# A change to a kernel

A Trainium2 kernel in Tile for eight cores. Each change is traced through the code before it is run; then its result is given, and at the end why.

## The inputs

From the reference program:

~~~python
kernel_name = 'mk_prb_d1_jaxref_r4_78d7f6'
_drawn_inputs = setup_float32
def setup_float32(seed: int=0):
    np.random.seed(seed)
    _w = jnp.asarray
    def _L0_attn_setup():
        import jax, jax.numpy as jnp
        import numpy as np
        D_MODEL = 256
        D_STATE = 16
        D_CONV = 4
        EXPAND = 2
        D_INNER = D_MODEL * EXPAND
        B_SZ = 2
        SEQ = 1024
        key = jax.random.key(0)
        ks = jax.random.split(key, 11)
        rn = lambda i, shape, scale=1.0: jax.random.normal(ks[i], shape, jnp.float32) * scale
        return {'x': rn(0, (B_SZ, SEQ, D_MODEL)), 'W_in': rn(1, (D_MODEL, D_INNER), D_MODEL ** (-0.5)), 'b_in': rn(2, (D_INNER,), 0.01), 'conv_w': rn(3, (D_INNER, 1, D_CONV), 0.1), 'conv_b': rn(4, (D_INNER,), 0.01), 'A': rn(5, (D_STATE, D_STATE), 0.1), 'Bp': rn(6, (D_STATE,)), 'Cp': rn(7, (D_STATE,)), 'Dp': rn(8, (1,)), 'W_out': rn(9, (D_INNER, D_MODEL), D_INNER ** (-0.5)), 'b_out': rn(10, (D_MODEL,), 0.01)}
    _L0_attn_in = _L0_attn_setup()
    def _L0_ffn_setup():
        import jax, jax.numpy as jnp
        import numpy as np
        NUM_HEADS = 16
        TOP_K = 2
        key = jax.random.key(0)
        ks = jax.random.split(key, 5)
        B, S, D, E = (4, 512, 256, 8)
        scale = 0.02
        return {'x': jax.random.normal(ks[0], (B, S, D), dtype=jnp.float32), 'W_qkv': jax.random.normal(ks[1], (D, 3 * D), dtype=jnp.float32) * scale, 'b_qkv': jnp.zeros((3 * D,), dtype=jnp.float32), 'W_gate': jax.random.normal(ks[2], (D, E), dtype=jnp.float32) * scale, 'b_gate': jnp.zeros((E,), dtype=jnp.float32), 'W_experts': jax.random.normal(ks[3], (E, D, D), dtype=jnp.float32) * scale, 'b_experts': jnp.zeros((E, D), dtype=jnp.float32)}
    _L0_ffn_in = _L0_ffn_setup()
    _d = {'L0_attn_x': _L0_attn_in['x'], 'L0_attn_W_in': _L0_attn_in['W_in'], 'L0_attn_b_in': _L0_attn_in['b_in'], 'L0_attn_conv_w': _L0_attn_in['conv_w'], 'L0_attn_conv_b': _L0_attn_in['conv_b'], 'L0_attn_A': _L0_attn_in['A'], 'L0_attn_Bp': _L0_attn_in['Bp'], 'L0_attn_Cp': _L0_attn_in['Cp'], 'L0_attn_Dp': _L0_attn_in['Dp'], 'L0_attn_W_out': _L0_attn_in['W_out'], 'L0_attn_b_out': _L0_attn_in['b_out'], 'L0_ffn_W_qkv': _L0_ffn_in['W_qkv'], 'L0_ffn_b_qkv': _L0_ffn_in['b_qkv'], 'L0_ffn_W_gate': _L0_ffn_in['W_gate'], 'L0_ffn_b_gate': _L0_ffn_in['b_gate'], 'L0_ffn_W_experts': _L0_ffn_in['W_experts'], 'L0_ffn_b_experts': _L0_ffn_in['b_experts']}
    _x0 = _d['L0_attn_x']
    _d['L0_attn_x'] = jax.random.normal(jax.random.fold_in(jax.random.key(0), 1), (8, 512, 256), dtype=_x0.dtype)
    del _x0
    return _d
def setup_float32(seed=0):
    import zlib
    import numpy as np
    out = dict(_drawn_inputs(seed))
    spreads = {'L0_ffn_b_qkv': (0.0, 0.1),
     'L0_ffn_b_gate': (0.0, 0.273),
     'L0_ffn_b_experts': (0.0, 0.361)}
    factors = {'L0_attn_b_in': 8.0, 'L0_attn_b_out': 6.082, 'L0_ffn_W_qkv': 4.433}
    for name, (base, spread) in spreads.items():
        noise = np.random.default_rng([zlib.crc32(name.encode()), seed]).standard_normal(out[name].shape)
        drawn = base * np.exp(spread * noise) if base else spread * noise
        out[name] = jnp.asarray(drawn.astype(out[name].dtype))
    for name, factor in factors.items():
        out[name] = (out[name] * factor).astype(out[name].dtype)
    return out
def setup_inputs():
    return {k: jnp.asarray(v).astype(jnp.bfloat16) for k, v in setup_float32(0).items()}
~~~

## The kernel

This version passes the check below.

~~~python
import concourse.bass as bass
import concourse.tile as tile
from concourse import mybir
from concourse.libnrt import PhysicalAddress, get_dma_mask_from_physical, logical_to_physical_core_id
BF = mybir.dt.bfloat16
F32 = mybir.dt.float32
ALU = mybir.AluOpType
AF = mybir.ActivationFunctionType
AX = mybir.AxisListType
ENG = mybir.EngineType
ALL = ("core_a", "core_b", "hbm")
def input_shard_spec():
    return {"L0_attn_x": (ALL, None, None)}
def kernel(tc: tile.TileContext, ins: dict, outs: list) -> None:
    nc = tc.nc
    with (
        tc.sbuf_pool(name="const", bufs=1) as cp,
        tc.sbuf_pool(name="work", bufs=2) as wp,
        tc.sbuf_pool(name="pt", bufs=64) as ptp,
        tc.psum_pool(name="sc", bufs=5) as scp,
        tc.psum_pool(name="mm", bufs=1) as mmp,
    ):
        with tc.manual_schedule(engines={ENG.PE, ENG.Activation, ENG.DVE, ENG.Pool, ENG.SP}):
            o_sb, every = _body(tc, nc, ins, cp, wp, ptp, scp, mmp)
            _gather(tc, nc, outs[0], o_sb, every)
def _gather(tc, nc, out, o_sb, every):
    ts = bass.ts
    with tc.collective(replica_groups=[list(range(8))], shared_outs=[e[:] for e in every], sems=4) as cc:
        for arm in tc.SwitchCoreId([ENG.Pool, ENG.SP], n=128):
            rank = arm.logical % 8
            base = arm.logical - rank
            dst = PhysicalAddress.from_phys(logical_to_physical_core_id(base))
            if rank == 0:
                cc.wait_entry_barrier(synchronizes=[e[:] for e in every])
                total = 0
                for r in range(1, 8):
                    m = get_dma_mask_from_physical(logical_to_physical_core_id(base + r), dst.phys)
                    total += bin(m).count("1")
                for s in range(4):
                    nc.sync.dma_start(out=out[0, ts(s, 128), :], in_=o_sb[s][:])
                    cc.wait_inc(cc.sems[s], total, acquire=[every[s][:]])
                    nc.sync.dma_start(out=out[1:8, ts(s, 128), :].rearrange("r p d -> p r d"), in_=every[s][:])
            else:
                mask = get_dma_mask_from_physical(int(arm) % 128, dst.phys)
                for s in range(4):
                    cc.remote_dma(every[s][:, rank - 1, :], o_sb[s][:], remote_sem=cc.sems[s],
                                  pid=dst.pnc, routing_id=dst.rid, dma_engine_mask=mask)
GUARD = 65536.0
POOL_CONV = (0,)
class _Stage:
    def __init__(self, name, engs, fn, deps, alloc, free, prio, bonus, lag):
        self.name, self.engs, self.fn, self.deps = name, engs, fn, deps
        self.alloc, self.free, self.prio, self.bonus, self.lag = alloc, free, prio, bonus, lag
    def run(self):
        self.fn(self.eng, self.bank)
def _order(stages, clock, banks, filler=None):
    clock, banks = dict(clock), dict(banks)
    lat = 0.12
    done, order, todo = {}, [], list(stages)
    holder = {h: b for b, h in banks.items() if isinstance(h, str)}
    while todo:
        best = None
        for t in todo:
            if any(d not in done for d in t.deps):
                continue
            bank, ready = None, 0.0
            if t.alloc:
                free = [(at, b) for b, at in banks.items() if not isinstance(at, str)]
                if not free:
                    continue
                ready, bank = min(free)
            for eng, cost in t.engs.items():
                at = max([clock[eng], ready] + [done[d][0] + (lat if done[d][1] != eng else 0.06) for d in t.deps])
                key = (at - t.bonus + (cost if len(t.engs) > 1 else 0.0) * 0.5, t.prio)
                if at <= clock[eng] + t.bonus:
                    key = (clock[eng], t.prio)
                if best is None or key < best[0]:
                    best = (key, t, eng, cost, at, bank)
        _, t, eng, cost, at, bank = best
        if eng == "PE" and at - clock["PE"] > 0.35:
            idle = [b for b, when in banks.items() if not isinstance(when, str) and when <= clock["PE"]]
            if idle:
                keep = _Stage("warm", {"PE": 0.0}, filler, (), None, None, 0, 0, 0)
                n = int((at - clock["PE"] - 0.1) / 0.24)
                keep.eng, keep.bank, keep.at = n, idle[0], clock["PE"]
                order.append(keep)
                banks[idle[0]] = clock["PE"] + 0.24 * n
                if t.alloc and bank == idle[0]:
                    at = max(at, banks[bank])
        t.eng, t.bank = eng, bank
        end = at + cost
        clock[eng] = end
        done[t.name] = (end + t.lag, eng)
        if t.alloc:
            holder[t.alloc] = bank
            banks[bank] = t.alloc
        if t.free:
            banks[holder.pop(t.free)] = end + lat
        t.at = at
        order.append(t)
        todo.remove(t)
    return order
def _body(tc, nc, ins, cp, wp, ptp, scp, mmp):
    ts = bass.ts
    V, P, S, T = nc.vector, nc.gpsimd, nc.scalar, nc.tensor
    kp = nc.dram_tensor("kp_scratch", [1, 640], BF)
    cd = nc.dram_tensor("c_scratch", [32, 128], BF)
    x = ins["L0_attn_x"]
    x_sb = cp.tile([128, 4, 256], BF, name="x_sb")
    xv = x[0, :, :].rearrange("(s p) d -> p s d", p=128)
    nc.sync.dma_start(out=x_sb[:, 0:2, :], in_=xv[:, 0:2, :])
    nc.scalar.dma_start(out=x_sb[:, 2:4, :], in_=xv[:, 2:4, :])
    a_bf = cp.tile([16, 32], BF, name="a_bf")
    A = ins["L0_attn_A"]
    wqkv = cp.tile([128, 2, 768], BF, name="wqkv")
    wv = ins["L0_ffn_W_qkv"][:, :].rearrange("(c p) n -> p c n", p=128)
    nc.sync.dma_start(out=wqkv[:, :, 0:512], in_=wv[:, :, 0:512])
    bq_bf = cp.tile([128, 6], BF, name="bq_bf")
    nc.sync.dma_start(out=bq_bf[:], in_=ins["L0_ffn_b_qkv"][:].rearrange("(c p) -> p c", p=128))
    nc.sync.dma_start(out=a_bf[:, 0:16], in_=A[:, :])
    nc.sync.dma_start(out=a_bf[:, 16:32], in_=A[:, :].rearrange("i j -> j i"))
    bc_bf = cp.tile([16, 2], BF, name="bc_bf")
    nc.sync.dma_start(out=bc_bf[:, 0:1], in_=ins["L0_attn_Bp"][:].unsqueeze(1))
    nc.sync.dma_start(out=bc_bf[:, 1:2], in_=ins["L0_attn_Cp"][:].unsqueeze(1))
    nc.sync.dma_start(out=wqkv[:, :, 512:768], in_=wv[:, :, 512:768])
    wones = cp.tile([128, 512], BF, name="wones")
    V.memset(wones[:], 1.0)
    ones = wones[:, 0:128]
    dum = cp.tile([128, 1], F32, name="dum")
    V.memset(dum[:], 0.0)
    zk = cp.tile([1, 128], BF, name="zk")
    V.memset(zk[:], 0.0)
    eps = cp.tile([128, 1], F32, name="eps")
    V.memset(eps[:], 1e-5)
    S.activation(out=dum[:], in_=dum[:], func=AF.Sqrt)
    ident = cp.tile([128, 128], BF, name="ident")
    P.affine_select(out=ident[:], in_=ones, pattern=[[-1, 128]], base=0, channel_multiplier=1,
                    compare_op=ALU.is_equal, fill=0.0)
    wg = cp.tile([128, 2, 8], BF, name="wg")
    P.dma_start(out=wg[:], in_=ins["L0_ffn_W_gate"][:, :].rearrange("(c p) n -> p c n", p=128))
    bg = cp.tile([128, 8], BF, name="bg")
    P.dma_start(out=bg[:], in_=ins["L0_ffn_b_gate"][:].unsqueeze(0).broadcast_to([128, 8]))
    ones_f = cp.tile([128, 4, 2], F32, name="ones_f")
    P.memset(ones_f[:], 1.0)
    blk = cp.tile([128, 4, 2], F32, name="blk")
    P.affine_select(out=blk[:], in_=ones_f[:], pattern=[[-32, 4], [-16, 2]], base=0, channel_multiplier=1,
                    compare_op=ALU.is_ge, fill=0.0)
    P.affine_select(out=blk[:], in_=blk[:], pattern=[[32, 4], [16, 2]], base=15, channel_multiplier=-1,
                    compare_op=ALU.is_ge, fill=0.0)
    vext = cp.tile([128, 4, 16, 17], BF, name="vext")
    P.memset(vext[:, :, :, 16:17], 1.0)
    S0 = cp.tile([16, 32], F32, name="S0")
    X = cp.tile([16, 16], F32, name="Xall")
    Y = cp.tile([16, 32], F32, name="Yall")
    P.tensor_copy(out=X[:, 0:1], in_=bc_bf[:, 0:1])
    P.tensor_copy(out=Y[:, 0:1], in_=bc_bf[:, 1:2])
    nc.sync.dma_start(out=kp[0:1, 0:128], in_=zk[:])
    d_bf = cp.tile([1, 1], BF, name="d_bf")
    nc.sync.dma_start(out=d_bf[:], in_=ins["L0_attn_Dp"][:].unsqueeze(1))
    cw_bf = cp.tile([128, 4, 4], BF, name="cw_bf")
    nc.sync.dma_start(out=cw_bf[:], in_=ins["L0_attn_conv_w"][:, 0, :].rearrange("(c p) j -> p c j", p=128))
    cb_bf = cp.tile([128, 4, 2], BF, name="cb_bf")
    nc.sync.dma_start(out=cb_bf[:, :, 0], in_=ins["L0_attn_conv_b"][:].rearrange("(c p) -> p c", p=128))
    nc.sync.dma_start(out=cb_bf[:, :, 1], in_=ins["L0_attn_b_in"][:].rearrange("(c p) -> p c", p=128))
    win = cp.tile([128, 2, 512], BF, name="win")
    nc.sync.dma_start(out=win[:], in_=ins["L0_attn_W_in"][:, :].rearrange("(c p) n -> p c n", p=128))
    wex = cp.tile([128, 8, 2, 256], BF, name="wex")
    for e2 in range(2):
        nc.sync.dma_start(out=wex[:, ts(e2, 4), :, :],
                          in_=ins["L0_ffn_W_experts"][ts(e2, 4), :, :].rearrange("e (c p) n -> p e c n", p=128))
    wout = cp.tile([128, 4, 256], BF, name="wout")
    def general(shape, dt=F32, bank=0):
        return mmp.tile(shape, dt, name=f"b{bank}", tag=f"b{bank}")
    warm = general([128, 512], bank=2)
    def dummy(n):
        for _ in range(n):
            T.matmul(warm[:, 0:256], lhsT=ones, rhs=wones[:, 0:256], start=True, stop=True)
    dummy(18)
    st6 = cp.tile([128, 4, 6], F32, name="st6")
    mv = cp.tile([128, 4, 2], F32, name="mv")
    rstd = cp.tile([128, 4], F32, name="rstd")
    xn = cp.tile([128, 4, 256], BF, name="xn")
    xnT = cp.tile([128, 2, 512], BF, name="xnT")
    for h in range(2):
        for s in (2 * h, 2 * h + 1):
            V.bn_stats(out=st6[:, s, :], in_=x_sb[:, s, :])
        for s in (2 * h, 2 * h + 1):
            V.bn_aggr(out=mv[:, s, :], in_=st6[:, s, :])
        S.activation(out=rstd[:, ts(h, 2)], in_=mv[:, ts(h, 2), 1], func=AF.Sqrt, bias=eps[:])
    mk = cp.tile([128, 2], F32, name="mk")
    bq = cp.tile([128, 6], F32, name="bq")
    nmr = cp.tile([128, 4], F32, name="nmr")
    for h in range(2):
        V.reciprocal(out=rstd[:, ts(h, 2)], in_=rstd[:, ts(h, 2)])
        s = 2 * h + 1
        V.scalar_tensor_tensor(out=nmr[:, s:s + 1], in0=mv[:, s, 0:1], scalar=-1.0, in1=rstd[:, s:s + 1],
                               op0=ALU.mult, op1=ALU.mult)
        S.activation(out=xn[:, s, :], in_=x_sb[:, s, :], func=AF.Identity, bias=nmr[:, s:s + 1],
                     scale=rstd[:, s:s + 1])
        s = 2 * h
        V.tensor_scalar(out=xn[:, s, :], in0=x_sb[:, s, :], scalar1=mv[:, s, 0:1], scalar2=rstd[:, s:s + 1],
                        op0=ALU.subtract, op1=ALU.mult)
        if h == 0:
            V.tensor_reduce(out=mk[:], in_=blk[:].rearrange("p g e -> p e g"), axis=AX.X, op=ALU.add)
    V.tensor_copy(out=bq[:], in_=bq_bf[:])
    S.activation(out=dum[:], in_=dum[:], func=AF.Exp)
    for h in range(2):
        tp = scp.tile([128, 2, 2, 128], BF, name="tp", tag="sc")
        for si in range(2):
            for c in range(2):
                T.transpose(out=tp[:, c, si, :], in_=xn[:, h * 2 + si, ts(c, 128)], identity=ident[:])
        dummy(2 - h)
        V.tensor_copy(out=xnT[:, :, ts(h, 256)], in_=tp[:].rearrange("p c s t -> p c (s t)"))
    qT2 = cp.tile([128, 2, 512], BF, name="qT2")
    kT2 = cp.tile([128, 2, 2, 512], BF, name="kT2")
    qT = [qT2[:, m, :] for m in range(2)]
    kT = [[kT2[:, m, e, :] for e in range(2)] for m in range(2)]
    qk_ps = {}
    def qk_mm(m, w, bank):
        qk_ps[m, w] = general([128, 512], bank=bank)
        qk_cols(m, w, 0, 512)
    def qk_cols(m, w, lo, hi):
        for c in range(2):
            T.matmul(qk_ps[m, w][:, lo:hi], lhsT=wqkv[:, c, w * 256 + m * 128:w * 256 + (m + 1) * 128],
                     rhs=xnT[:, c, lo:hi], start=(c == 0), stop=(c == 1))
    def bias_evac(eng, out, ps, bias):
        if eng == "ACT":
            S.activation(out=out, in_=ps, func=AF.Identity, bias=bias)
        else:
            V.tensor_scalar(out=out, in0=ps, scalar1=bias, scalar2=None, op0=ALU.add)
    def q_evac(m, eng):
        bias_evac(eng, qT[m], qk_ps[m, 0][:], bq[:, m:m + 1])
    def k_evac(m, e):
        V.tensor_scalar(out=kT[m][e], in0=qk_ps[m, 1][:], scalar1=bq[:, 2 + m:3 + m],
                        scalar2=mk[:, e:e + 1], op0=ALU.add, op1=ALU.mult)
    st = {"S": S0}
    stages = []
    def add(name, eng, cost, fn, deps=(), alloc=None, free=None, prio=50, bonus=0.0, lag=0.0):
        stages.append(_Stage(name, eng if isinstance(eng, dict) else {eng: cost}, fn, tuple(deps), alloc, free, prio,
                             bonus, lag))
    t_att = cp.tile([128, 4, 256], F32, name="t_att")
    units, accs, live = {}, {}, {}
    pts = cp.tile([128, 64, 4, 128], BF, name="pts")
    def scores(k):
        s, m, e = k // 4, (k // 2) % 2, k % 2
        for r in range(4):
            units[k, r] = scp.tile([128, 4, 128], F32, name="s_ps", tag="sc")
        for kt in range(4):
            for r in range(4):
                T.matmul(units[k, r][:, kt, :], lhsT=kT[m][e][32 * r:32 * r + 32, ts(kt, 128)],
                         rhs=qT[m][32 * r:32 * r + 32, ts(s, 128)], start=True, stop=True)
    def exps(k, r):
        S.activation(out=pts[:, 4 * k + r, :, :], in_=units.pop((k, r))[:], func=AF.Exp, scale=0.25)
        live["pts"] = 4 * k + r + 1
    def pv(i, e, bank):
        m = i % 2
        if e == 0:
            accs[i] = general([128, 8, 17], bank=bank)
        acc = accs[i]
        for r in range(4):
            hl = 2 * r + e
            for kt in range(4):
                T.matmul(acc[:, hl, :], lhsT=pts[:, 8 * i + 4 * e + r, kt, :], rhs=vext[:, kt, m * 8 + hl, :],
                         start=(kt == 0), stop=(kt == 3))
    def norm(i):
        s, m = i // 2, i % 2
        acc = accs.pop(i)
        live["n"] = i + 1
        rc = wp.tile([128, 8], F32, name="rc")
        V.reciprocal(out=rc[:], in_=acc[:, :, 16])
        V.tensor_tensor(out=t_att[:, s, ts(m, 128)].rearrange("p (h d) -> p h d", d=16),
                        in0=acc[:, :, 0:16], in1=rc[:].unsqueeze(2).to_broadcast([128, 8, 16]), op=ALU.mult)
    add("q0mm", "PE", 0.4, lambda e, b: qk_cols(0, 0, 128, 512), ["S0"], prio=5)
    add("q0", {"ACT": 0.45, "DVE": 0.5}, 0, lambda e, b: bias_evac(e, qT[0][:, 128:512], qk_ps[0, 0][:, 128:512], bq[:, 0:1]),
        ["q0mm"], free="q0", prio=12)
    add("cwb", "DVE", 0.15, lambda e, b: (V.tensor_copy(out=cb[:], in_=cb_bf[:]), V.tensor_copy(out=cw[:], in_=cw_bf[:])), prio=13)
    add("tanhA", "ACT", 0.12, lambda e, b: S.activation(out=S0[:], in_=a_bf[:], func=AF.Tanh), prio=0)
    add("k01", "DVE", 0.72, lambda e, b: k_evac(0, 1), free="k0", prio=5)
    add("q1mm", "PE", 0.55, lambda e, b: qk_mm(1, 0, b), alloc="q1", prio=10)
    add("k1mm", "PE", 0.55, lambda e, b: qk_mm(1, 1, b), alloc="k1", prio=10)
    add("q1", {"ACT": 0.57, "DVE": 0.66}, 0, lambda e, b: q_evac(1, e), ["q1mm"], free="q1", prio=10)
    add("k10", "DVE", 0.72, lambda e, b: k_evac(1, 0), ["k1mm"], prio=10)
    add("k11", "DVE", 0.72, lambda e, b: k_evac(1, 1), ["k1mm", "k10"], free="k1", prio=20)
    for k in range(16):
        kk = ("", "k01", "k10", "k11")[k % 4]
        deps = [kk] if kk else []
        if (k // 2) % 2:
            deps.append("q1")
        elif k >= 4:
            deps.append("q0")
        if k:
            deps.append(f"E{k - 1}.2")
        if k == 0:
            deps.append("start")
        add(f"S{k}", "PE", 0.48, lambda e, b, k=k: scores(k), deps, prio=0, bonus=0.3)
        for r in range(4):
            add(f"E{k}.{r}", "ACT", 0.478, lambda e, b, k=k, r=r: exps(k, r), [f"S{k}"], prio=2, bonus=0.1)
    for i in range(7):
        add(f"P{i}", "PE", 0.87, lambda e, b, i=i: (pv(i, 0, b), pv(i, 1, b)), ["V0", "V1", f"E{2 * i + 1}.3"],
            alloc=f"acc{i}", prio=31)
        add(f"N{i}", "DVE", 0.35, lambda e, b, i=i: norm(i), [f"P{i}"], free=f"acc{i}", prio=8)
    add("P7.0", "PE", 0.43, lambda e, b: pv(7, 0, b), ["E14.3", "P6"], alloc="acc7", prio=3)
    add("P7.1", "PE", 0.43, lambda e, b: pv(7, 1, b), ["E15.3", "P7.0"], prio=3)
    add("N7", "DVE", 0.35, lambda e, b: norm(7), ["P7.1"], free="acc7", prio=1)
    sq = cp.tile([128, 4, 512], BF, name="sq")
    wsel = cp.tile([128, 4, 4, 8], BF, name="wsel")
    id32 = cp.tile([32, 32], F32, name="id32")
    nm = cp.tile([32, 1], F32, name="nm")
    nrow = cp.tile([1, 32], F32, name="nrow")
    safe = cp.tile([1, 1], mybir.dt.int32, name="safe")
    res = cp.tile([128, 4, 256], F32, name="res")
    P.memset(wsel[:], 0.0)
    for j in range(4):
        P.tensor_copy(out=wsel[:, j, j, :], in_=blk[:].rearrange("p g e -> p (g e)"))
    P.memset(id32[:], 1.0)
    P.affine_select(out=id32[:], in_=id32[:], pattern=[[-1, 32]], base=0, channel_multiplier=1,
                    compare_op=ALU.is_equal, fill=0.0)
    def square(j, src):
        P.tensor_tensor(out=sq[:, j, :], in0=src, in1=src, op=ALU.mult)
    def norms(b):
        ps = st["nrm"] = general([32, 512], bank=b)
        for j in range(4):
            T.matmul(ps[:], lhsT=wsel[:, j, :, :].rearrange("p a g -> p (a g)"), rhs=sq[:, j, :],
                     start=(j == 0), stop=(j == 3))
    def norm_tr(b):
        st["nt"] = general([1, 32], bank=b)
        T.matmul(st["nt"][:], lhsT=nm[:], rhs=id32[:], start=True, stop=True)
    def flag():
        V.tensor_copy(out=nrow[:], in_=st["nt"][:])
        V.tensor_tensor(out=nrow[:, 0:16], in0=nrow[:, 0:16], in1=nrow[:, 16:32], op=ALU.mult)
        V.tensor_reduce(out=nrow[:, 0:1], in_=nrow[:, 0:16], axis=AX.X, op=ALU.max)
        V.tensor_scalar(out=safe[:], in0=nrow[:, 0:1], scalar1=GUARD, scalar2=None, op0=ALU.is_le)
    def guard(b):
        ok = nc.values_load(safe[:], min_val=0, max_val=1)
        with tc.If(ok == 0):
            with tc.For_i(0, 2) as m, tc.For_i(0, 4) as s:
                for e in range(2):
                    for r in range(4):
                        hl = 2 * r + e
                        ps = general([128, 512], bank=b)
                        kh = wp.tile([128, 512], BF, name="kh")
                        V.tensor_scalar(out=kh[:], in0=kT2[:, bass.ds(m, 1), e, :].rearrange("p a t -> p (a t)"),
                                        scalar1=blk[:, r, e:e + 1], scalar2=None, op0=ALU.mult)
                        T.matmul(ps[:], lhsT=qT2[:, bass.ds(m, 1), bass.ds(s * 128, 128)].rearrange("p a t -> p (a t)"),
                                 rhs=kh[:], start=True, stop=True)
                        mx = wp.tile([128, 1], F32, name="mx")
                        V.tensor_reduce(out=mx[:], in_=ps[:], axis=AX.X, op=ALU.max)
                        V.tensor_scalar(out=mx[:], in0=mx[:], scalar1=-0.25, scalar2=None, op0=ALU.mult)
                        pe = wp.tile([128, 512], BF, name="pe")
                        S.activation(out=pe[:], in_=ps[:], func=AF.Exp, scale=0.25, bias=mx[:])
                        tp = general([128, 4, 128], BF, bank=b)
                        for kt in range(4):
                            T.transpose(out=tp[:, kt, :], in_=pe[:, ts(kt, 128)], identity=ident[:])
                        pT = wp.tile([128, 4, 128], BF, name="pT")
                        V.tensor_copy(out=pT[:], in_=tp[:])
                        ac = general([128, 17], bank=b)
                        for kt in range(4):
                            T.matmul(ac[:], lhsT=pT[:, kt, :],
                                     rhs=vext[:, kt, bass.ds(m * 8 + hl, 1), :].rearrange("p a d -> p (a d)"),
                                     start=(kt == 0), stop=(kt == 3))
                        rc = wp.tile([128, 1], F32, name="rc1")
                        V.reciprocal(out=rc[:], in_=ac[:, 16:17])
                        dst = res[:, bass.ds(s, 1), bass.ds(m * 128 + hl * 16, 16)].rearrange("p a d -> p (a d)")
                        V.scalar_tensor_tensor(out=dst, in0=ac[:, 0:16], scalar=rc[:], in1=dst, op0=ALU.mult, op1=ALU.add)
            V.memset(qT2[:], 0.0)
            V.memset(vext[:, :, :, 0:16], 0.0)
            V.memset(pts[:, 0:live["pts"], :, :], 1.0)
            for ps in units.values():
                V.memset(ps[:], 0.0)
            for ps in accs.values():
                V.memset(ps[:, :, 0:16], 0.0)
                V.memset(ps[:, :, 16:17], 1.0)
            for i in range(live.get("n", 0)):
                V.memset(t_att[:, i // 2, ts(i % 2, 128)], 0.0)
    add("res", "POOL", 1.6, lambda e, b: P.tensor_copy(out=res[:], in_=x_sb[:]), prio=9)
    add("sq0", "POOL", 1.1, lambda e, b: square(0, qT[0]), ["q0"], prio=7)
    add("sq1", "POOL", 1.1, lambda e, b: square(1, qT[1]), ["q1"], prio=7)
    for m in range(2):
        add(f"sk{m}a", "POOL", 1.1, lambda e, b, m=m: P.tensor_tensor(
            out=sq[:, 2 + m, :], in0=kT[m][0], in1=kT[m][1], op=ALU.add), [("k01", "k11")[m]], prio=7)
        add(f"sk{m}b", "POOL", 1.1, lambda e, b, m=m: square(2 + m, sq[:, 2 + m, :]), [f"sk{m}a"], prio=7)
    add("nrm", "PE", 1.05, lambda e, b: norms(b), ["sq0", "sq1", "sk0b", "sk1b"], alloc="nrm", prio=3)
    add("nmx", "DVE", 0.6, lambda e, b: V.tensor_reduce(out=nm[:], in_=st["nrm"][0:32, :], axis=AX.X, op=ALU.max),
        ["nrm"], free="nrm", prio=3)
    add("ntr", "PE", 0.15, lambda e, b: norm_tr(b), ["nmx"], alloc="ntr", prio=3)
    add("flag", "DVE", 0.75, lambda e, b: flag(), ["ntr"], free="ntr", prio=3, lag=1.3)
    add("guard", "PE", 0.5, lambda e, b: guard(b), ["flag", "V0", "V1", "k11", "q1", "res"], alloc="guard", prio=1)
    add("guard_", "PE", 0.0, lambda e, b: None, ["guard"], free="guard", prio=1)
    cbc = cp.tile([128, 8, 512], BF, name="cbc")
    xc = [[cp.tile([128, 2, 256], BF, name=f"xc{h}{e}") for e in range(8)] for h in range(2)]
    g = cp.tile([128, 4, 8], F32, name="g")
    gm = cp.tile([128, 4, 8], F32, name="gm")
    gi = cp.tile([128, 4, 8], mybir.dt.uint32, name="gi")
    gf = cp.tile([128, 4, 2], F32, name="gf")
    ge = cp.tile([128, 4, 8], F32, name="ge")
    sel = cp.tile([128, 4, 2, 8], F32, name="sel")
    gs = cp.tile([128, 4], F32, name="gs")
    cmb = cp.tile([128, 8, 4], BF, name="cmb")
    io_i = cp.tile([128, 8], mybir.dt.int32, name="io_i")
    io_f = cp.tile([128, 8], F32, name="io_f")
    P.iota(io_i[:], pattern=[[1, 8]], base=0, channel_multiplier=0)
    P.tensor_copy(out=io_f[:], in_=io_i[:])
    def gate_mm(b):
        lg = st["lg"] = general([128, 4, 8], bank=b)
        for s in range(4):
            for c in range(2):
                T.matmul(lg[:, s, :], lhsT=xnT[:, c, ts(s, 128)], rhs=wg[:, c, :], start=(c == 0), stop=(c == 1))
    def gate_max():
        V.tensor_tensor(out=g[:], in0=st["lg"][:], in1=bg[:].unsqueeze(1).to_broadcast([128, 4, 8]), op=ALU.add)
        for s in range(4):
            V.max(out=gm[:, s, :], in_=g[:, s, :])
        V.tensor_tensor(out=ge[:], in0=g[:], in1=gm[:, :, 0:1].to_broadcast([128, 4, 8]), op=ALU.subtract)
    def gate_top2():
        for s in range(4):
            V.max_index(out=gi[:, s, :], in_max=gm[:, s, :], in_values=g[:, s, :])
        V.tensor_copy(out=gf[:], in_=gi[:, :, 0:2])
        V.tensor_tensor(out=sel[:], in0=gf[:].unsqueeze(3).to_broadcast([128, 4, 2, 8]),
                        in1=io_f[:].unsqueeze(1).unsqueeze(1).to_broadcast([128, 4, 2, 8]), op=ALU.is_equal)
        V.tensor_tensor(out=sel[:, :, 0, :], in0=sel[:, :, 0, :], in1=sel[:, :, 1, :], op=ALU.add)
    def gate_comb():
        V.tensor_reduce(out=gs[:], in_=ge[:], axis=AX.X, op=ALU.add)
        V.reciprocal(out=gs[:], in_=gs[:])
        V.tensor_tensor(out=ge[:], in0=ge[:], in1=gs[:].unsqueeze(2).to_broadcast([128, 4, 8]), op=ALU.mult)
        V.tensor_tensor(out=cmb[:].rearrange("p e s -> p s e"), in0=ge[:], in1=sel[:, :, 0, :], op=ALU.mult)
    def c_tr(b):
        cps = st["cps"] = general([32, 128], BF, bank=b)
        T.transpose(out=cps[:], in_=cmb[:].rearrange("p e s -> p (e s)"), identity=ident[:])
    def c_out():
        csb = cp.tile([32, 128], BF, name="csb")
        V.tensor_copy(out=csb[:], in_=st["cps"][:])
        nc.sync.dma_start(out=cd[:, :], in_=csb[:])
        for h in range(2):
            nc.sync.dma_start(out=cbc[:, :, ts(h, 256)],
                              in_=cd[:, :].rearrange("(e h s) t -> e h (s t)", e=8, h=2)[:, h, :].unsqueeze(0)
                              .broadcast_to([128, 8, 256]))
        nc.sync.dma_start(out=cT[0:8, :], in_=cd[:, :].rearrange("(e s) t -> e (s t)", e=8))
        nc.sync.dma_start(out=wout[:], in_=ins["L0_attn_W_out"][:, :].rearrange("(c p) n -> p c n", p=128))
    add("lg", "PE", 0.35, lambda e, b: gate_mm(b), alloc="lg", prio=6)
    add("gmax", "DVE", 0.75, lambda e, b: gate_max(), ["lg"], free="lg", prio=7)
    add("gexp", "ACT", 0.12, lambda e, b: S.activation(out=ge[:], in_=ge[:], func=AF.Exp), ["gmax"], prio=1)
    add("gtop", "DVE", 0.75, lambda e, b: gate_top2(), ["gmax"], prio=6)
    add("gcmb", "DVE", 0.6, lambda e, b: gate_comb(), ["gtop", "gexp"], prio=6)
    add("ctr", "PE", 0.15, lambda e, b: c_tr(b), ["gcmb"], alloc="cps", prio=4)
    add("cout", "DVE", 0.15, lambda e, b: c_out(), ["ctr"], free="cps", prio=4, lag=5.9)
    add("cbc1", "SP", 0.1, lambda e, b: None, ["cout"], lag=1.7)
    brow = cp.tile([128, 256], BF, name="brow")
    cT = cp.tile([128, 512], BF, name="cT")
    upad = cp.tile([128, 4, 520], BF, name="upad")
    P.memset(upad[:, :, 0:8], 0.0)
    P.memset(brow[:], 0.0)
    P.memset(cT[:], 0.0)
    P.memset(cT[0:32, :], 1.0)
    jrev = cp.tile([128, 128], BF, name="jrev")
    P.affine_select(out=jrev[:], in_=ones, pattern=[[1, 128]], base=-127, channel_multiplier=1,
                    compare_op=ALU.is_equal, fill=0.0)
    nc.sync.dma_start(out=brow[0:8, :], in_=ins["L0_ffn_b_experts"][:, :])
    nc.sync.dma_start(out=brow[8:9, :], in_=ins["L0_attn_b_out"][:].unsqueeze(0))
    nc.sync.dma_start(out=brow[9:10, :], in_=ins["L0_ffn_b_qkv"][512:768].unsqueeze(0))
    cw = cp.tile([128, 4, 4], F32, name="cw")
    cb = cp.tile([128, 4, 2], F32, name="cb")
    def v_mm(s2, b):
        ps = st["v", s2] = general([128, 2, 256], bank=b)
        for si in range(2):
            for c in range(2):
                T.matmul(ps[:, si, :], lhsT=xnT[:, c, ts(s2 * 2 + si, 128)], rhs=wqkv[:, c, 512:768],
                         start=(c == 0), stop=(c == 1))
    def copy(eng, out, in_):
        if eng == "ACT":
            S.copy(out=out, in_=in_)
        else:
            V.tensor_copy(out=out, in_=in_)
    def v_evac(s2, eng):
        copy(eng, vext[:, 2 * s2:2 * s2 + 2, :, 0:16], st["v", s2][:].rearrange("p s (h d) -> p s h d", d=16))
    for s2 in range(2):
        add(f"Vmm{s2}", "PE", 0.53, lambda e, b, s2=s2: v_mm(s2, b), alloc=f"V{s2}", prio=11)
        add(f"V{s2}", {"DVE": 0.6, "ACT": 0.55}, 0, lambda e, b, s2=s2: v_evac(s2, e), [f"Vmm{s2}"], free=f"V{s2}", prio=11)
    def chain_mm(step, b):
        ps = st["ch"] = general([16, 64], bank=b)
        PW, PT = st["S"][:, 0:16], st["S"][:, 16:32]
        if step < 8:
            T.matmul(ps[:, 0:16], lhsT=PT, rhs=PW, start=True, stop=True)
            T.matmul(ps[:, 16:32], lhsT=PW, rhs=PT, start=True, stop=True)
        n = 2 ** (step % 4) if step < 8 else 16
        if step < 4:
            T.matmul(ps[:, 32:32 + n], lhsT=PT, rhs=X[:, 0:n], start=True, stop=True)
        else:
            T.matmul(ps[:, 32:32 + n], lhsT=PW, rhs=Y[:, 0:n], start=True, stop=True)
    def chain_cp(step):
        ps = st["ch"]
        n = 2 ** (step % 4) if step < 8 else 16
        if step < 8:
            s2 = st["S"] = cp.tile([16, 32], F32, name=f"S{step + 1}")
            V.tensor_copy(out=s2[:], in_=ps[:, 0:32])
        dst = X if step < 4 else Y
        V.tensor_copy(out=dst[:, n:2 * n], in_=ps[:, 32:32 + n])
    def k_mm(b):
        st["kps"] = general([32, 16], bank=b)
        T.matmul(st["kps"][:], lhsT=Y[:], rhs=X[:], start=True, stop=True)
    def k_out():
        kf = cp.tile([32, 16], F32, name="kf")
        V.tensor_copy(out=kf[:], in_=st["kps"][:])
        V.tensor_tensor(out=kf[0:1, 0:1], in0=kf[0:1, 0:1], in1=d_bf[:], op=ALU.add)
        kb = cp.tile([32, 16], BF, name="kb")
        V.tensor_scalar(out=kb[:], in0=kf[:], scalar1=0.5, scalar2=None, op0=ALU.mult)
        nc.sync.dma_start(out=kp[0:1, 128:640].rearrange("a (j i) -> (a j) i", i=16), in_=kb[:])
        hk = st["hk"] = cp.tile([128, 512], BF, name="hk")
        src = kp[0:1, 0:512]
        nc.sync.dma_start(out=hk[:], in_=bass.AP(tensor=src.tensor, offset=1, ap=[[1, 128], [1, 512]]))
    for i in range(9):
        add(f"cm{i}", "PE", 0.16, lambda e, b, i=i: chain_mm(i, b), [f"cc{i - 1}"] if i else ["start", "tanhA"], alloc=f"ch{i}",
            prio=1, lag=0.1)
        add(f"cc{i}", "DVE", 0.17, lambda e, b, i=i: chain_cp(i), [f"cm{i}"], free=f"ch{i}", prio=1)
    add("km", "PE", 0.1, lambda e, b: k_mm(b), ["cc8"], alloc="km", prio=1, lag=0.1)
    add("ko", "DVE", 0.35, lambda e, b: k_out(), ["km"], free="km", prio=1, lag=5.2)
    G = cp.tile([128, 512], BF, name="G")
    def g_mm(b):
        st["g"] = general([128, 512], bank=b)
        T.matmul(st["g"][:], lhsT=jrev[:], rhs=st["hk"][:], start=True, stop=True)
    add("gm", "PE", 0.27, lambda e, b: g_mm(b), ["ko"], alloc="gm", prio=35)
    add("G", {"DVE": 0.6, "ACT": 0.5}, 0, lambda e, b: copy(e, G[:], st["g"][:]), ["gm"], free="gm", prio=12)
    yc = {}
    vc = [cp.tile([128, 512], BF, name=f"vc{c}") for c in range(4)]
    vn = cp.tile([128, 4, 512], BF, name="vn")
    yT = [cp.tile([128, 512], BF, name=f"yT{c}") for c in range(4)]
    def u_mm(c, b):
        ps = st["u", c] = general([128, 512], bank=b)
        for k in range(2):
            T.matmul(ps[:], lhsT=win[:, k, ts(c, 128)], rhs=xnT[:, k, :], start=(k == 0), stop=(k == 1))
    def conv_v(c, j):
        if j == 0:
            yc[c] = cp.tile([128, 512], F32, name=f"yconv{c}")
            V.tensor_scalar(out=yc[c][:], in0=upad[:, c, 5:517], scalar1=cw[:, c, 0:1], scalar2=cb[:, c, 0:1],
                            op0=ALU.mult, op1=ALU.add)
        else:
            V.scalar_tensor_tensor(out=yc[c][:] if j < 3 else vc[c][:], in0=upad[:, c, 5 + j:517 + j],
                                   scalar=cw[:, c, j:j + 1], in1=yc[c][:], op0=ALU.mult, op1=ALU.add)
    def conv_p(c, j):
        if j == 0:
            yc[c] = cp.tile([128, 512], F32, name=f"yconv{c}")
            P.tensor_scalar(out=yc[c][:], in0=upad[:, c, 5:517], scalar1=cw[:, c, 0:1], scalar2=cb[:, c, 0:1],
                            op0=ALU.mult, op1=ALU.add)
        else:
            t = wp.tile([128, 512], F32, name="tconv")
            P.tensor_scalar(out=t[:], in0=upad[:, c, 5 + j:517 + j], scalar1=cw[:, c, j:j + 1], scalar2=1.0,
                            op0=ALU.mult, op1=ALU.mult)
            P.tensor_tensor(out=yc[c][:] if j < 3 else vc[c][:], in0=t[:], in1=yc[c][:], op=ALU.add)
    def tr_mm(c, b):
        ps = st["t", c] = general([128, 4, 128], BF, bank=b)
        for a in range(4):
            T.transpose(out=ps[:, a, :], in_=vc[c][:, ts(a, 128)], identity=ident[:])
    def z_mm(c, b):
        ps = st["z", c] = general([128, 512], bank=b)
        for a in range(4):
            T.matmul(ps[:, 128 * a:512], lhsT=vn[:, a, ts(c, 128)], rhs=G[:, 0:512 - 128 * a],
                     start=(a == 0), stop=(a == 3), skip_group_check=True)
    def z_tanh(c):
        th = st["th", c] = wp.tile([128, 512], F32, name="th")
        S.activation(out=th[:], in_=st["z", c][:], func=AF.Tanh)
    for c in range(4):
        pool = c in POOL_CONV
        add(f"um{c}", "PE", 0.53, lambda e, b, c=c: u_mm(c, b), alloc=f"u{c}", prio=16 + c)
        add(f"u{c}", {"ACT": 0.62, "DVE": 0.66}, 0,
            lambda e, b, c=c: bias_evac(e, upad[:, c, 8:520], st["u", c][:], cb[:, c, 1:2]), [f"um{c}", "cwb"],
            free=f"u{c}", prio=16 + c)
        for j in range(4):
            deps = [f"u{c}"] if j == 0 else [f"cv{c}.{j - 1}"]
            if pool:
                add(f"cv{c}.{j}", "POOL", 0.75 if j == 0 else 2.0, lambda e, b, c=c, j=j: conv_p(c, j), deps, prio=10 + c)
            else:
                add(f"cv{c}.{j}", "DVE", 0.46 if j == 0 else 0.67, lambda e, b, c=c, j=j: conv_v(c, j), deps, prio=20 + c)
        add(f"tm{c}", "PE", 0.28, lambda e, b, c=c: tr_mm(c, b), [f"cv{c}.3"], alloc=f"t{c}", prio=32)
        add(f"t{c}", "DVE", 0.33, lambda e, b, c=c: V.tensor_copy(out=vn[:, :, ts(c, 128)], in_=st["t", c][:]),
            [f"tm{c}"], free=f"t{c}", prio=9)
        add(f"zm{c}", "PE", 0.66, lambda e, b, c=c: z_mm(c, b), [f"t{c}", "G"], alloc=f"z{c}", prio=34)
        add(f"th{c}", "ACT", 0.478, lambda e, b, c=c: z_tanh(c), [f"zm{c}"], prio=1)
        add(f"y{c}", "DVE", 0.6, lambda e, b, c=c: V.scalar_tensor_tensor(
            out=yT[c][:], in0=st["th", c][:], scalar=1.0, in1=st["z", c][:], op0=ALU.add, op1=ALU.mult), [f"th{c}"],
            free=f"z{c}", prio=9)
    base = [cp.tile([128, 256], F32, name=f"base{s}") for s in range(4)]
    o_sb = [cp.tile([128, 256], BF, name=f"o_sb{s}") for s in range(4)]
    every = [cp.tile([128, 7, 256], BF, name=f"every{s}") for s in range(4)]
    def moe_mul(h, e, eng):
        (V if eng == "DVE" else P).tensor_tensor(
            out=xc[h][e][:], in0=xnT[:, :, ts(h, 256)],
            in1=cbc[:, e, ts(h, 256)].unsqueeze(1).to_broadcast([128, 2, 256]), op=ALU.mult)
    def moe_mm(s, part, b):
        h, si = s // 2, s % 2
        fresh = part == 0 and s < 2
        if fresh:
            st["m", s] = general([128, 256], bank=b)
        ps = st["m", s]
        for e in range(4 * part, 4 * part + 4):
            for c in range(2):
                T.matmul(ps[:], lhsT=xc[h][e][:, c, ts(si, 128)], rhs=wex[:, e, c, :],
                         start=(fresh and e == 0 and c == 0), stop=False)
        if part == 1:
            T.matmul(ps[:], lhsT=cT[:, ts(s, 128)], rhs=brow[:], start=False, stop=True)
    def wout_mm(s, b):
        ps = st["m" if s >= 2 else "w", s] = general([128, 256], bank=b)
        for c in range(4):
            T.matmul(ps[:], lhsT=yT[c][:, ts(s, 128)], rhs=wout[:, c, :], start=(c == 0), stop=(c == 3 and s < 2))
    def accum(s, key, first):
        V.tensor_tensor(out=base[s][:], in0=st[key, s][:], in1=res[:, s, :] if first else base[s][:], op=ALU.add)
    def final(s, lo, hi):
        V.tensor_tensor(out=o_sb[s][:, lo:hi], in0=t_att[:, s, lo:hi], in1=base[s][:, lo:hi], op=ALU.add)
    for h in range(2):
        for e_ in range(8):
            add(f"x{h}.{e_}", {"DVE": 0.335} if h == 0 else {"POOL": 1.107}, 0,
                lambda e, b, h=h, e_=e_: moe_mul(h, e_, e), ["cbc1" if h else "cout"], prio=19 if h == 0 else 25)
    for s in range(4):
        h = s // 2
        wd = [f"y{c}" for c in range(4)]
        lo, hi = [f"x{h}.{i}" for i in range(4)], [f"x{h}.{i}" for i in range(4, 8)]
        add(f"W{s}", "PE", 0.53, lambda e, b, s=s: wout_mm(s, b), wd + ([f"B{s}"] if s < 2 else lo + hi),
            alloc=f"w{s}" if s < 2 else f"m{s}", prio=50 + s)
        add(f"M{s}.0", "PE", 1.05, lambda e, b, s=s: moe_mm(s, 0, b), lo + ([f"W{s}"] if s >= 2 else []),
            alloc=f"m{s}" if s < 2 else None, prio=60 + s if s < 2 else 49)
        add(f"M{s}.1", "PE", 1.18, lambda e, b, s=s: moe_mm(s, 1, b), [f"M{s}.0"] + hi, prio=33)
        add(f"B{s}", "DVE", 0.335, lambda e, b, s=s: accum(s, "m", True), [f"M{s}.1"], free=f"m{s}", prio=9)
        if s < 2:
            add(f"A{s}", "DVE", 0.335, lambda e, b, s=s: accum(s, "w", False), [f"W{s}", f"B{s}"], free=f"w{s}", prio=9)
        if s < 3:
            add(f"F{s}", "DVE", 0.335, lambda e, b, s=s: final(s, 0, 256),
                [f"A{s}" if s < 2 else f"B{s}", f"N{2 * s}", f"N{2 * s + 1}"], prio=14)
    add("F3a", "DVE", 0.2, lambda e, b: final(3, 0, 128), ["B3", "N6"], prio=14)
    add("F3", "DVE", 0.2, lambda e, b: final(3, 128, 256), ["B3", "N7"], prio=1)
    qk_ps[0, 1] = general([128, 512], bank=1)
    qk_ps[0, 0] = general([128, 512], bank=0)
    qk_cols(0, 1, 0, 256)
    qk_cols(0, 0, 0, 128)
    qk_cols(0, 1, 256, 512)
    bias_evac("DVE", qT[0][:, 0:128], qk_ps[0, 0][:, 0:128], bq[:, 0:1])
    k_evac(0, 0)
    add("start", "PE", 0.0, lambda e, b: None, prio=0, lag=0.1)
    def filler(n, bank):
        ps = general([128, 512], bank=bank)
        for _ in range(n):
            T.matmul(ps[:], lhsT=ones, rhs=wones[:], start=True, stop=True)
    for t in _order(stages, {"PE": 7.3, "ACT": 7.2, "DVE": 7.9, "POOL": 9.0, "SP": 9.0}, {0: "q0", 1: "k0", 2: 7.0}, filler):
        t.run()
    return o_sb, every
~~~

## The check

Each version is built for the chip and then run in the instruction-level simulator with its race detector on. The run must end, and the outputs must be finite and agree with the reference within bounds. A version can fail by a data race, a semaphore race, a deadlock, NaN or inf, wrong values, a read of memory that it has not written, or a refusal by the build. The simulator fills memory that was never written with NaN and refuses most reads of bytes that still belong to an earlier tile. Tile gives a tile its slot at its first write; tiles of one tag take their slots in the order in which the code first writes them, while other ready work may be reordered; a deadlock over slots is found when the kernel is built.

## Change 1, to the kernel above

~~~diff
--- before.py
+++ after.py
@@ -55,7 +55,8 @@
         self.fn(self.eng, self.bank)
 def _order(stages, clock, banks, filler=None):
     clock, banks = dict(clock), dict(banks)
-    lat = 0.12
+    lat = {"PE": 0.2, "ACT": 0.2, "DVE": 0.15, "POOL": 0.15, "SP": 0.0}
+    own = {"PE": 0.0, "ACT": 0.05, "DVE": 0.12, "POOL": 0.1, "SP": 0.0}
     done, order, todo = {}, [], list(stages)
     holder = {h: b for b, h in banks.items() if isinstance(h, str)}
     while todo:
@@ -70,7 +71,7 @@
                     continue
                 ready, bank = min(free)
             for eng, cost in t.engs.items():
-                at = max([clock[eng], ready] + [done[d][0] + (lat if done[d][1] != eng else 0.06) for d in t.deps])
+                at = max([clock[eng], ready] + [done[d][0] + (lat[done[d][1]] if done[d][1] != eng else own[eng]) for d in t.deps])
                 key = (at - t.bonus + (cost if len(t.engs) > 1 else 0.0) * 0.5, t.prio)
                 if at <= clock[eng] + t.bonus:
                     key = (clock[eng], t.prio)
@@ -95,7 +96,7 @@
             holder[t.alloc] = bank
             banks[bank] = t.alloc
         if t.free:
-            banks[holder.pop(t.free)] = end + lat
+            banks[holder.pop(t.free)] = end + lat[eng]
         t.at = at
         order.append(t)
         todo.remove(t)
@@ -203,6 +204,8 @@
         if h == 0:
             V.tensor_reduce(out=mk[:], in_=blk[:].rearrange("p g e -> p e g"), axis=AX.X, op=ALU.add)
     V.tensor_copy(out=bq[:], in_=bq_bf[:])
+    mb = cp.tile([128, 1], F32, name="mb")
+    V.tensor_tensor(out=mb[:], in0=bq[:, 2:3], in1=mk[:, 0:1], op=ALU.mult)
     S.activation(out=dum[:], in_=dum[:], func=AF.Exp)
     for h in range(2):
         tp = scp.tile([128, 2, 2, 128], BF, name="tp", tag="sc")
@@ -274,7 +277,6 @@
     add("q0", {"ACT": 0.45, "DVE": 0.5}, 0, lambda e, b: bias_evac(e, qT[0][:, 128:512], qk_ps[0, 0][:, 128:512], bq[:, 0:1]),
         ["q0mm"], free="q0", prio=12)
     add("cwb", "DVE", 0.15, lambda e, b: (V.tensor_copy(out=cb[:], in_=cb_bf[:]), V.tensor_copy(out=cw[:], in_=cw_bf[:])), prio=13)
-    add("tanhA", "ACT", 0.12, lambda e, b: S.activation(out=S0[:], in_=a_bf[:], func=AF.Tanh), prio=0)
     add("k01", "DVE", 0.72, lambda e, b: k_evac(0, 1), free="k0", prio=5)
     add("q1mm", "PE", 0.55, lambda e, b: qk_mm(1, 0, b), alloc="q1", prio=10)
     add("k1mm", "PE", 0.55, lambda e, b: qk_mm(1, 1, b), alloc="k1", prio=10)
@@ -298,10 +300,10 @@
     for i in range(7):
         add(f"P{i}", "PE", 0.87, lambda e, b, i=i: (pv(i, 0, b), pv(i, 1, b)), ["V0", "V1", f"E{2 * i + 1}.3"],
             alloc=f"acc{i}", prio=31)
-        add(f"N{i}", "DVE", 0.35, lambda e, b, i=i: norm(i), [f"P{i}"], free=f"acc{i}", prio=8)
+        add(f"N{i}", "DVE", 0.45, lambda e, b, i=i: norm(i), [f"P{i}"], free=f"acc{i}", prio=8)
     add("P7.0", "PE", 0.43, lambda e, b: pv(7, 0, b), ["E14.3", "P6"], alloc="acc7", prio=3)
     add("P7.1", "PE", 0.43, lambda e, b: pv(7, 1, b), ["E15.3", "P7.0"], prio=3)
-    add("N7", "DVE", 0.35, lambda e, b: norm(7), ["P7.1"], free="acc7", prio=1)
+    add("N7", "DVE", 0.45, lambda e, b: norm(7), ["P7.1"], free="acc7", prio=1)
     sq = cp.tile([128, 4, 512], BF, name="sq")
     wsel = cp.tile([128, 4, 4, 8], BF, name="wsel")
     id32 = cp.tile([32, 32], F32, name="id32")
@@ -416,12 +418,15 @@
         V.tensor_copy(out=gf[:], in_=gi[:, :, 0:2])
         V.tensor_tensor(out=sel[:], in0=gf[:].unsqueeze(3).to_broadcast([128, 4, 2, 8]),
                         in1=io_f[:].unsqueeze(1).unsqueeze(1).to_broadcast([128, 4, 2, 8]), op=ALU.is_equal)
-        V.tensor_tensor(out=sel[:, :, 0, :], in0=sel[:, :, 0, :], in1=sel[:, :, 1, :], op=ALU.add)
-    def gate_comb():
+    def gate_sel():
+        P.tensor_tensor(out=sel[:, :, 0, :], in0=sel[:, :, 0, :], in1=sel[:, :, 1, :], op=ALU.add)
+    def gate_sum():
         V.tensor_reduce(out=gs[:], in_=ge[:], axis=AX.X, op=ALU.add)
         V.reciprocal(out=gs[:], in_=gs[:])
-        V.tensor_tensor(out=ge[:], in0=ge[:], in1=gs[:].unsqueeze(2).to_broadcast([128, 4, 8]), op=ALU.mult)
-        V.tensor_tensor(out=cmb[:].rearrange("p e s -> p s e"), in0=ge[:], in1=sel[:, :, 0, :], op=ALU.mult)
+    def gate_comb():
+        P.tensor_tensor(out=ge[:], in0=ge[:], in1=sel[:, :, 0, :], op=ALU.mult)
+        P.tensor_tensor(out=cmb[:].rearrange("p e s -> p s e"), in0=ge[:],
+                        in1=gs[:].unsqueeze(2).to_broadcast([128, 4, 8]), op=ALU.mult)
     def c_tr(b):
         cps = st["cps"] = general([32, 128], BF, bank=b)
         T.transpose(out=cps[:], in_=cmb[:].rearrange("p e s -> p (e s)"), identity=ident[:])
@@ -439,9 +444,11 @@
     add("gmax", "DVE", 0.75, lambda e, b: gate_max(), ["lg"], free="lg", prio=7)
     add("gexp", "ACT", 0.12, lambda e, b: S.activation(out=ge[:], in_=ge[:], func=AF.Exp), ["gmax"], prio=1)
     add("gtop", "DVE", 0.75, lambda e, b: gate_top2(), ["gmax"], prio=6)
-    add("gcmb", "DVE", 0.6, lambda e, b: gate_comb(), ["gtop", "gexp"], prio=6)
+    add("gsel", "POOL", 0.2, lambda e, b: gate_sel(), ["gtop"], prio=1)
+    add("gsum", "DVE", 0.33, lambda e, b: gate_sum(), ["gexp"], prio=6)
+    add("gcmb", "POOL", 0.4, lambda e, b: gate_comb(), ["gsel", "gsum"], prio=1)
     add("ctr", "PE", 0.15, lambda e, b: c_tr(b), ["gcmb"], alloc="cps", prio=4)
-    add("cout", "DVE", 0.15, lambda e, b: c_out(), ["ctr"], free="cps", prio=4, lag=5.9)
+    add("cout", "DVE", 0.15, lambda e, b: c_out(), ["ctr"], free="cps", prio=4, lag=5.7)
     add("cbc1", "SP", 0.1, lambda e, b: None, ["cout"], lag=1.7)
     brow = cp.tile([128, 256], BF, name="brow")
     cT = cp.tile([128, 512], BF, name="cT")
@@ -485,14 +492,14 @@
             T.matmul(ps[:, 32:32 + n], lhsT=PT, rhs=X[:, 0:n], start=True, stop=True)
         else:
             T.matmul(ps[:, 32:32 + n], lhsT=PW, rhs=Y[:, 0:n], start=True, stop=True)
-    def chain_cp(step):
+    def chain_cp(step, eng):
         ps = st["ch"]
         n = 2 ** (step % 4) if step < 8 else 16
         if step < 8:
             s2 = st["S"] = cp.tile([16, 32], F32, name=f"S{step + 1}")
-            V.tensor_copy(out=s2[:], in_=ps[:, 0:32])
+            copy(eng, s2[:], ps[:, 0:32])
         dst = X if step < 4 else Y
-        V.tensor_copy(out=dst[:, n:2 * n], in_=ps[:, 32:32 + n])
+        copy(eng, dst[:, n:2 * n], ps[:, 32:32 + n])
     def k_mm(b):
         st["kps"] = general([32, 16], bank=b)
         T.matmul(st["kps"][:], lhsT=Y[:], rhs=X[:], start=True, stop=True)
@@ -507,11 +514,11 @@
         src = kp[0:1, 0:512]
         nc.sync.dma_start(out=hk[:], in_=bass.AP(tensor=src.tensor, offset=1, ap=[[1, 128], [1, 512]]))
     for i in range(9):
-        add(f"cm{i}", "PE", 0.16, lambda e, b, i=i: chain_mm(i, b), [f"cc{i - 1}"] if i else ["start", "tanhA"], alloc=f"ch{i}",
-            prio=1, lag=0.1)
-        add(f"cc{i}", "DVE", 0.17, lambda e, b, i=i: chain_cp(i), [f"cm{i}"], free=f"ch{i}", prio=1)
+        add(f"cm{i}", "PE", 0.25, lambda e, b, i=i: chain_mm(i, b), [f"cc{i - 1}"] if i else ["start"], alloc=f"ch{i}",
+            prio=1)
+        add(f"cc{i}", {"DVE": 0.18, "ACT": 0.14}, 0, lambda e, b, i=i: chain_cp(i, e), [f"cm{i}"], free=f"ch{i}", prio=1)
     add("km", "PE", 0.1, lambda e, b: k_mm(b), ["cc8"], alloc="km", prio=1, lag=0.1)
-    add("ko", "DVE", 0.35, lambda e, b: k_out(), ["km"], free="km", prio=1, lag=5.2)
+    add("ko", "DVE", 0.5, lambda e, b: k_out(), ["km"], free="km", prio=1, lag=4.5)
     G = cp.tile([128, 512], BF, name="G")
     def g_mm(b):
         st["g"] = general([128, 512], bank=b)
@@ -630,12 +637,13 @@
     qk_cols(0, 0, 0, 128)
     qk_cols(0, 1, 256, 512)
     bias_evac("DVE", qT[0][:, 0:128], qk_ps[0, 0][:, 0:128], bq[:, 0:1])
-    k_evac(0, 0)
+    S.activation(out=kT[0][0], in_=qk_ps[0, 1][:], func=AF.Identity, bias=mb[:], scale=mk[:, 0:1])
+    S.activation(out=S0[:], in_=a_bf[:], func=AF.Tanh)
     add("start", "PE", 0.0, lambda e, b: None, prio=0, lag=0.1)
     def filler(n, bank):
         ps = general([128, 512], bank=bank)
         for _ in range(n):
             T.matmul(ps[:], lhsT=ones, rhs=wones[:], start=True, stop=True)
-    for t in _order(stages, {"PE": 7.3, "ACT": 7.2, "DVE": 7.9, "POOL": 9.0, "SP": 9.0}, {0: "q0", 1: "k0", 2: 7.0}, filler):
+    for t in _order(stages, {"PE": 7.9, "ACT": 7.95, "DVE": 7.15, "POOL": 9.0, "SP": 9.0}, {0: "q0", 1: "k0", 2: 7.0}, filler):
         t.run()
     return o_sb, every
~~~

### Trace

1. The hunks, in order.
 - `_order`: the scalar `lat` becomes a dict by producing engine, and `own` is added.
 - `mb` [128,1] F32 in `cp`, from `bq[:, 2:3]` and `mk[:, 0:1]`.
 - Stage `tanhA` is removed, and a direct Tanh into `S0` is added near the end.
 - `N{i}` costs rise.
 - The last add of `gate_top2` becomes `gate_sel` (Pool), and `gate_comb` is split into `gate_sum` (DVE) and `gate_comb` (Pool). Buffers: `sel`, `ge`, `gs`, `cmb`.
 - `chain_cp` takes an engine. Buffers: `S1`..`S8`, `X`, `Y`, and the chain's bank.
 - Costs and lags of `cm`, `cc`, `ko` and `cout` change.
 - `kT[0][0]` is evacuated from `qk_ps[0, 1]` (bank 1) on ScalarE.
 - Starting clocks change.

2. The dict lookups. `lat[done[d][1]]` needs a key for each engine that can end a stage. Stage engines are PE, ACT, DVE, POOL and SP (`cbc1`), and both dicts hold all five. The "warm" filler goes straight into `order` and never into `done`. In `end + lat[eng]`, `eng` was rebound by `_, t, eng, cost, at, bank = best`, so it is the chosen engine.

3. Can the new times produce an illegal order? A stage is considered only when `any(d not in done ...)` is false, so declared dependencies hold under any costs. A bank is handed out only while its entry is not a string, and it stays a string until the `free` stage runs. At the start, bank 0 is "q0", bank 1 is "k0" and bank 2 is 7.0. Emission never writes a new `b1` tile before the old one's last access. The filler picks only non-string banks.
 Can all three banks be held with nothing able to free one? Each holder's finishing stages need no further bank: `q0mm`/`q0`, `k01`, `N{i}` after `P{i}`, `P7.1` (no alloc), `M2.0`/`M2.1` after `W2`, `guard_`, `y{c}`. With m0 and m1 held, the rest of `M0.1` needs only the DVE products `x0.*`. `best` is therefore never None.

4. Undeclared dependencies are where a reorder could hurt.
 - `wout` is loaded inside `c_out`, and `W0` reads it. `W0` needs `B0`, then `M0.1`, then `x0.*`, then `cout`; `W2` needs `x1.*`, then `cbc1`, then `cout`. Both come after the load.
 - `P{i}` names only `E{2i+1}.3` but also reads what `E{2i}.3` wrote. Both have prio 2 and bonus 0.1, `E{2i}.3` is ready no later, and the strict `key < best[0]` keeps the earlier entry of `todo`. First pair: `E0.3` before `E1.3`; middle: `E6.3` before `E7.3`; last: `E14.3`, named outright by `P7.0`.
 - The "sc" tag has 5 slots, and `S{k}` writes 4 tiles after `E{k-1}.2`. Three were freed and one is spare, so four are available.
 - `th` has 2 slots. A third `th` emitted before the `y` of both earlier ones would wait on a later `y`. Each `y{c}` has prio 9 on DVE and becomes ready just after its `th{c}`, while a third `th` comes two ACT turns or more after the first. Even if they crossed, `y{c}` needs only `th{c}` and `z{c}`. A cycle would need a DVE instruction ahead of that `y{c}` that waits for ACT work after the third `th`. The modelled times make this remote.

5. The `live["pts"]` lookup in `guard` raises KeyError if no exp precedes it. `guard` needs `flag`, then `ntr`, `nmx`, `nrm` and six Pool squares or adds of 1.1 each from 9.0, plus `res`. `E0.0` is ready just after `S0`, near 8.5. Many exps come first.
 Does `B0` read `res` before the guard would alter it? That matters only when the flag is unsafe. q and k have deviation about 16 × 0.02 × 4.433 = 1.42, so a 16-wide squared norm averages about 32 and peaks near 110; the product is about 12000, below 65536. The branch is not taken on this input.

6. `mb` and the new `kT[0][0]`. The removed call computed (ps + bq[2]) × mk[0]. The new one computes mk[0] × ps + mb with mb = bq[2] × mk[0]: equal up to rounding, and zero where mk is 0. `bq` is written by the copy one line above, and `mk` by the `tensor_reduce` in the h == 0 pass, both on DVE and both earlier. ScalarE may read PSUM, and the skill's ScalarE page gives func(scale × in + bias) with [128,1] operands for both. `sk0a` and `S0` read `kT[0][0]` after its emission; `S0` hangs on "start", but the ACT write is already in the program, so the data dependency is tracked.

7. Bank 1 now has two readers on different engines: the ScalarE Identity and the DVE `k01`. The skill's PSUM page says even read against read on one bank and quadrant collides. Does anything order them? Both access the single tile `qk_ps[0, 1]`, and Tile serializes any same-bank pair of two engines within a tensor. That rule covers this pair, with no cycle: the ACT read waits only on PE and `mb`, and `k01` follows it. The next `b1` tile waits for both readers.

8. `tanhA` removal. Who writes `S0` before `cm0`? The line `S.activation(out=S0[:], in_=a_bf[:], func=AF.Tanh)` covers all [16,32], and both halves of `a_bf` are loaded by the two sync DMAs. It is emitted before the `_order` loop runs. No other dependency list names `tanhA`; `cm0` now has `["start"]`. PE waits on ACT, which waits on matmuls already issued: no cycle.

9. The chain on either engine. `copy` is defined before `chain_cp` and maps "ACT" to `S.copy`, else to `V.tensor_copy`. Step 0: n = 1, copies `ps[:, 0:32]` to `S1` and column 32 to `X[:, 1:2]`. Step 4: n = 1, `Y[:, 1:2]`. Step 7: n = 8, `S8` and `Y[:, 8:16]`. Step 8: n = 16, only `Y[:, 16:32]`. All copied columns were written by that step's matmuls. `X[:, 0:1]` and `Y[:, 0:1]` come from Pool first. `st["ch"]` is replaced only by `cm{i+1}`, which needs `cc{i}`. Both copies of one step share an engine, so a bank sees PE and then one reader.

10. The gate. `gtop` writes `sel`; `gsel` adds slot 1 into slot 0 on Pool. `gsum` reduces `ge` after `gexp`. `gcmb` overwrites `ge` only after `gsum`, so the sum still covers all eight experts. The result is ge × sel × 1/sum, as before in another order. Every Pool operand (`sel`, `ge`, `gs`, `cmb`) is SBUF, which respects the ban on GpSimd in PSUM. Both Pool multiplies stay within the same partitions, so no Q7 core reads what another wrote. `ctr` waits for `gcmb`.

11. Space: `mb` is one small padded tile. The large tiles add to about 182,720 bytes plus 14,336 in `wp`, against roughly 212,992 usable, which leaves several KiB beyond the small tiles.

12. Weighing. No step found a fault. The riskiest new access is the ScalarE read of `qk_ps[0, 1]` beside the DVE read in `k01`, closed by both being accesses of one tile that Tile orders by bank. The remaining doubt is a slot wait under the changed emission order. The forecast is a pass.

Verdict before the run: it passes the check (chance of passing: 91 in 100).

### Result

The version passed the check.

## Why change 1 passed

A near version was refused by the build:

~~~text
AssertionError: tensor_tensor on nc.gpsimd: is_equal with in0 dt.float32, in1 dt.float32 and out dt.float32 has no Pool-engine datapath: with a floating-point out the Pool engine runs only pow, or add, subtract and mult on floating-point inputs (neuron-cc: NCC_IBIR766 "the Pool engine only supports pow/add/subtract/mult for float TensorTensor", or NCC_IXCG966 / NCC_IXCG083 when in0 is a 32- or 64-bit integer); use nc.vector.tensor_tensor
~~~

From that version to this one:

~~~diff
--- before.py
+++ after.py
@@ -416,8 +416,8 @@
         for s in range(4):
             V.max_index(out=gi[:, s, :], in_max=gm[:, s, :], in_values=g[:, s, :])
+        V.tensor_copy(out=gf[:], in_=gi[:, :, 0:2])
+        V.tensor_tensor(out=sel[:], in0=gf[:].unsqueeze(3).to_broadcast([128, 4, 2, 8]),
+                        in1=io_f[:].unsqueeze(1).unsqueeze(1).to_broadcast([128, 4, 2, 8]), op=ALU.is_equal)
     def gate_sel():
-        P.tensor_copy(out=gf[:], in_=gi[:, :, 0:2])
-        P.tensor_tensor(out=sel[:], in0=gf[:].unsqueeze(3).to_broadcast([128, 4, 2, 8]),
-                        in1=io_f[:].unsqueeze(1).unsqueeze(1).to_broadcast([128, 4, 2, 8]), op=ALU.is_equal)
         P.tensor_tensor(out=sel[:, :, 0, :], in0=sel[:, :, 0, :], in1=sel[:, :, 1, :], op=ALU.add)
     def gate_sum():
@@ -444,6 +444,6 @@
     add("gmax", "DVE", 0.75, lambda e, b: gate_max(), ["lg"], free="lg", prio=7)
     add("gexp", "ACT", 0.12, lambda e, b: S.activation(out=ge[:], in_=ge[:], func=AF.Exp), ["gmax"], prio=1)
-    add("gtop", "DVE", 0.33, lambda e, b: gate_top2(), ["gmax"], prio=6)
-    add("gsel", "POOL", 0.6, lambda e, b: gate_sel(), ["gtop"], prio=1)
+    add("gtop", "DVE", 0.75, lambda e, b: gate_top2(), ["gmax"], prio=6)
+    add("gsel", "POOL", 0.2, lambda e, b: gate_sel(), ["gtop"], prio=1)
     add("gsum", "DVE", 0.33, lambda e, b: gate_sum(), ["gexp"], prio=6)
     add("gcmb", "POOL", 0.4, lambda e, b: gate_comb(), ["gsel", "gsum"], prio=1)
~~~

The change moves gate work from VectorE to Pool, and the Pool opcode is where it could most easily have broken. The rule comes from the near version's message: with a floating-point output, Pool's `tensor_tensor` runs only pow, or add, subtract and mult on floating-point inputs.

The near version put `P.tensor_tensor(out=sel[:], ... op=ALU.is_equal)` inside `gate_sel`. There `gf`, `io_f` and `sel` are all F32, and the build refused it, naming `is_equal` with three float32 operands.

The passing version keeps that compare and the index copy on VectorE in `gate_top2`: `V.tensor_tensor(out=sel[:], ... op=ALU.is_equal)`. Pool receives only `P.tensor_tensor(... op=ALU.add)` on `sel`, and two `op=ALU.mult` calls in `gate_comb`, the second of which writes BF16 `cmb`. All of these are on the message's list, and none has a PSUM operand.

The order also holds. `gsel` names `gtop`, and `gcmb` names `["gsel", "gsum"]`, so Pool overwrites `ge` only after `gate_sum` has reduced it.

The other new risk is ScalarE and VectorE both reading `qk_ps[0, 1]`. Both are accesses to one tile, and Tile serializes two engines within a bank.

On a chip. No chip run of this version is shown, and a pass in the simulator leaves that open.

The trace in hindsight. The forecast was right, and step 10 came nearest to the deciding place. It showed that Pool's operands are in SBUF and that the dependencies hold, but it never tested whether Pool can run the opcodes. It therefore passed over the difference that the near version exposes, and step 12 named the bank 1 reads as the riskiest access.

Step 5, "near 8.5", is false: `S0` runs from 8.0 to 8.48, and `lat["PE"]` adds 0.2, so `E0.0` is ready at 8.68. Its conclusion stands.

Step 7, "waits only on PE and `mb`", is false: the call also reads `scale=mk[:, 0:1]`, though `mk` is written before `mb` on DVE.

Step 4 left the `th` slots at "remote", and step 5 estimated a peak "near 110". The pass settles that no slot deadlock was found in the order built.

To carry over. When a change moves elementwise work from VectorE to Pool, check each moved instruction's opcode and dtypes against what Pool runs, as well as its memory space: for a `tensor_tensor` with a floating-point output a compare such as `is_equal` is refused, while add and mult on floating-point inputs are accepted.
